# A change to a kernel

A Trainium2 kernel in raw Bass. Each change is traced through the code before it is run; then its result is given, and at the end why.

## The inputs

From the reference program:

~~~python
kernel_name = 'mk_cond_seq_d2_seqx_r2_1227d1'
~~~

The reference program's inputs, by name, type and shape:

~~~text
x: float32 [16, 512, 512]
condB_t: float32 [16]
itok_B_0_7: int32 [16]
L0_cond_W1: float32 [128, 512]
L0_cond_b1: float32 [512]
L0_cond_W2: float32 [512, 512]
L0_cond_b2: float32 [512]
L0_cond_Wsc: float32 [512, 512]
L0_cond_bsc: float32 [512]
L0_cond_Wsh: float32 [512, 512]
L0_cond_bsh: float32 [512]
L0_cond_gamma: float32 [512, 512]
L0_cond_beta: float32 [512, 512]
L0_cond_W_in: float32 [512, 512]
L0_cond_b_in: float32 [512]
L0_cond_W_out: float32 [512, 512]
L0_cond_b_out: float32 [512]
L1_cond_Wi: float32 [8, 512, 2048]
L1_cond_bi: float32 [8, 2048]
L1_cond_Wo: float32 [8, 2048, 512]
L1_cond_bo: float32 [8, 512]
L1_cond_gamma: float32 [8, 512]
L1_cond_beta: float32 [8, 512]
~~~

## The kernel

This version passes the check below. Parts that the changes do not touch are left out, as marked.

~~~python
from contextlib import ExitStack
import numpy as np
import concourse.bass as bass
from concourse import mybir
P = 128
F32 = mybir.dt.float32
F32R = mybir.dt.float32r
I32 = mybir.dt.int32
ACT = mybir.ActivationFunctionType
ALU = mybir.AluOpType
AXIS_X = mybir.AxisListType.X
B, S, D = 16, 512, 512
EMB = 128
EXPERTS, HID = 8, 2048
DC = D // P
ST = S // P
HT = HID // P
STEPS = B * HT
FIRST_PAIR = 2
LAG = 2
LAST = 5
EPS_A = 1e-5
EPS_B = 1e-12
# ... lines 24 to 27 left out
ROUND = float(3 << 22)
PI_BELOW = 3.1415925
X_STATS, X_TOTALS, X_CENTRE, X_AFFINE, X_SILU, X_SPLIT, W_IN = range(7)
A_TOTALS, A_CENTRE, A_AFFINE, A_SILU, A_SPLIT, W_OUT, BO = range(7, 14)
STAGE_AT = {X_STATS: (-3,), X_TOTALS: (-1,), X_CENTRE: (-1,), X_AFFINE: (0,), X_SILU: (0,),
# ... lines 33 to 39 left out
STATS_FIRST = 1
BO_FIRST = 1
R_EVAC, R_STATS, R_CENTRE, R_OUT = 2, 6, 11, 12
TURN_AT = {2: (0, 1), 3: (1, 6), 4: (6, 11), 5: (11, 16)}
TURN_AT_0 = {2: (0, 3), 5: (3, 5), 7: (5, 9), 8: (9, 13), 9: (13, 16)}
BLOCK = 32
QUADS = [(h, s) for h in range(P // BLOCK) for s in range(P // BLOCK)]
def turn_of(b, which):
    return 2 * b + which
def splits_before(turn):
    return (DC - 1) * min(turn, 2) + DC * max(turn - 2, 0)
def splits_of(b, which, c):
    return splits_before(turn_of(b, which)) + (c if b == 0 else c + 1)
def block_a_due(k, stage):
    for b in range(1, B):
        for m, at in enumerate((STAGE_AT_1 if b == 1 else STAGE_AT)[stage]):
            if k == HT * (b - 1) + at:
                yield b, m
def last_norm_due(k, at):
    b, rest = divmod(k - at, HT)
    if rest == 0 and 0 <= b - 1 < B - 1:
        yield b - 1
def const_columns():
    half = EMB // 2
    step = np.float32(-np.log(10000.0) / (half - 1))
    freq = np.exp((np.arange(half, dtype=np.float32) * step).astype(np.float64)).astype(np.float32)
    turns = np.repeat(np.float32([0.0, 0.25]), half)
    radians = np.repeat(np.float32([0.0, np.pi / 2]), half)
    return np.stack([np.concatenate([freq, freq]), turns, radians], axis=1).astype(np.float32)
def build(nc, xT, itok, head, W1, W2, cond_w, bias_rows, affine, W_in, W_out,
          expert_w, expert_bi, expert_rows, mv_dram, y):
    ctx = ExitStack()
    with ctx:
        def sb(name, shape, dt=F32):
            return ctx.enter_context(nc.sbuf_tensor(name, shape, dt))
        def ps(name):
            return ctx.enter_context(nc.psum_tensor(name, [P, 512], F32))
        def sem(name):
            return ctx.enter_context(nc.semaphore(name))
        affine_sb = sb("affine_sb", [P, DC, 2, S])
# ... lines 80 to 82 left out
        work = sb("work", [P, DC, S])
# ... lines 84 to 87 left out
        NSTAGE = 3
        stage = sb("stage", [P, NSTAGE, 2, 2, 512])
        NWI, NWO = 2, 3
# ... lines 91 to 95 left out
        NG = 3
        g_hi = sb("g_hi", [P, NG, S], F32R)
        g_lo = sb("g_lo", [P, NG, S], F32R)
        EXTRA = STEPS - LAST + NG
        def of_k(ring, slots, extra, part):
            def at(k):
                if k < EXTRA:
                    return ring[:, k % slots, :]
                return extra[:, 2 * (k - EXTRA) + part, :]
            return at
# ... lines 106 to 119 left out
        cond_sb = sb("cond_sb", [P, DC, 2, BLOCK])
        bn = sb("bn", [P, DC, 6])
        mean_less = sb("mean_less", [P, DC])
        mv = sb("mv", [P, 2, 2])
        mv_all = sb("mv_all", [P, 2, P, 2])
        mean_bn = sb("mean_bn", [P, 2, 6])
        mean_all = sb("mean_all", [P, 4, 2])
        var_sum = sb("var_sum", [P, 2])
        var_part = sb("var_part", [P, 2])
        rstd_all = sb("rstd", [P, 4])
        minus_half = sb("minus_half", [P, ST])
        average = sb("average", [P, P])
        dev = sb("dev", [P, 2, 2])
        bn_r = sb("bn_r", [P, ST, 6])
        mv_r = sb("mv_r", [P, ST, 2])
        ve_r = sb("ve_r", [P, ST])
        rstd_r = sb("rstd_r", [P, ST])
        w1_raw = g_sb[:, 0, :]
        t_sb, cc, small_sb = head_sb[:, 0:B], head_sb[:, B:B + 3], head_sb[:, B + 3:]
        b_in = small_sb[:, BIN:BIN + DC]
        w2_raw = stage[:, 0].rearrange("p a b n -> p (a b) n")
        def cond_raw(m):
            return stage[:, 1 + m // 2, m % 2].rearrange("p h (c n) -> p (h c) n", n=2 * P)
        b2_row, bcond_row = (x_sb[1][0:1, a:b, :].rearrange("p c n -> p (c n)") for a, b in ((0, 1), (1, 3)))
        ones = rows[0:1, 0, :]
        w_raw = [r_sb, x2_turned]
        out_acc = [ps(f"out_acc{n}") for n in range(ST)]
        hid_ps = [ps(f"hid_ps{n}") for n in range(2)]
        blk_ps = [ps(f"blk_ps{n}") for n in range(2)]
# ... lines 149 to 154 left out
        ld_w_in = [sem(f"ld_w_in{c}") for c in range(DC)]
        ld_w_out = sem("ld_w_out")
# ... lines 157 to 165 left out
        s_m1turn = sem("s_m1turn")
        s_pad, s_ones = sem("s_pad"), sem("s_ones")
        s_zero, s_average = sem("s_zero"), sem("s_average")
        s_whi, s_wlo = sem("s_whi"), [sem("s_wlo0"), sem("s_wlo1")]
        s_wlopool = sem("s_wlopool")
        s_avg = sem("s_avg")
        s_dev, s_mean0, s_sq, s_var0 = sem("s_dev"), sem("s_mean0"), sem("s_sq"), sem("s_var0")
        s_half = sem("s_half")
        s_bn, s_bnbias = sem("s_bn"), sem("s_bnbias")
        s_mv = sem("s_mv")
        st_mv = sem("st_mv")
        ld_mv = sem("ld_mv")
        s_mean_bn, s_var_sum = sem("s_mean_bn"), sem("s_var_sum")
        s_mean = sem("s_mean")
        s_ve, s_ve2 = sem("s_ve"), sem("s_ve2")
        s_stat = sem("s_stat")
        s_cen, s_aff = sem("s_cen"), sem("s_aff")
        s_silu, s_hhi = sem("s_silu"), sem("s_hhi")
        s_hlo = sem("s_hlo")
        s_blk = sem("s_blk")
# ... lines 186 to 196 left out
        s_r, s_rbn, s_rmv, s_rcen, s_rout = (sem(f"s_r{n}") for n in ("", "bn", "mv", "cen", "out"))
        s_rve, s_rstd = sem("s_rve"), sem("s_rstd")
        ticks = range(STEPS + LAG)
        def mean_var(b, which):
            return mean_all[:, 2 * (b % 2) + which, :]
        def mean(b, which):
            return mean_var(b, which)[:, 0:1]
        def rstd(b, which):
            return rstd_all[:, 2 * (b % 2) + which:2 * (b % 2) + which + 1]
        def block_bank(b, which, m):
            if b:
                return blk_ps[m % 2]
            return cond_bank[m] if which else out_acc[m]
        cond_bank = hid_ps + blk_ps
        stat_bank = [out_acc[0], blk_ps[1]]
        m1_bank, m2_bank = out_acc[2], out_acc[3]
        def half(t, h):
            return t[:, h * (DC // 2):(h + 1) * (DC // 2), :].rearrange("p c n -> p (c n)")
        block = ctx.enter_context(nc.Block())
        @block.sync
        def _(sp):
            def load(dst, src, done):
                sp.dma_start(dst, src).then_inc(done, 16)
            def load_cond(c):
                load(cond_raw(c).rearrange("p c n -> p (c n)"), cond_w[c], ld_cond[c])
            def load_affine(c):
                load(affine_sb[:, c], affine[c].rearrange("a p n -> p a n"), ld_affine[c])
            def load_w_in(c):
                load(w_raw[0][:, c, :], W_in[c * P:(c + 1) * P, :], ld_w_in[c])
# ... lines 226 to 244 left out
            def load_x(b):
                if b >= 2:
                    sp.wait_ge(s_turn, len(QUADS) * (b - 1))
                else:
                    sp.wait_ge(s_blk, DC)
                load(x_sb[b % 2][:, :, :], xT[b].rearrange("(c p) n -> p c n", p=P), ld_x[b % 2])
            def load_pair(p, expert):
                slot = p % NSTAGE
                if p < NSTAGE:
                    if p:
                        sp.wait_ge(s_mmcond, 2 * p)
                    else:
                        sp.wait_ge(s_mm2, 1)
                else:
                    sp.wait_ge(s_wolo, 2 * (p - NSTAGE) + 2)
                src = expert_w[bass.ds(expert, 1), p % (HT // 2)].rearrange("e p n -> p (e n)")
                sp.dma_start(stage[:, slot].rearrange("p a b n -> p (a b n)"), src) \
                  .then_inc(ld_stage[slot], 16)
            def load_bi(b, expert):
                if b >= 2:
                    sp.wait_ge(s_ghi, HT * (b - 1))
                    sp.wait_ge(s_bo, DC * (b - 1))
                sp.dma_start(bi_sb[:, b % 2, :], expert_bi[bass.ds(expert, 1)]
                             .rearrange("e p n -> p (e n)")).then_inc(ld_bi[b % 2], 16)
            def load_rows(b, expert):
                if b >= 1:
                    sp.wait_ge(s_rout, ST * b)
                sp.dma_start(rows[:, :, :].rearrange("p a n -> p (a n)"),
                             expert_rows[bass.ds(expert, 1), :].to_broadcast([P, 2 * D])) \
                  .then_inc(ld_rows, 16)
            def store_y(b):
                sp.wait_ge(s_rout, ST * (b + 1))
                sp.dma_start(y[b].rearrange("(s p) n -> p s n", p=P), r_sb[:, :, :]) \
                  .then_inc(st_y, 16)
# ... lines 279 to 303 left out
        def _(pe):
            def strips(bank, src, w, width, start=False, stop=False):
                for j in range(P // BLOCK):
                    last = pe.matmul(bank[BLOCK * j:BLOCK * (j + 1), 0:width], src, w(j),
                                     start=start, stop=stop)
                return last
            zeros = x2_hi[0][:, 0, :]
            def keep_warm(bank, n):
                for _ in range(n):
                    pe.matmul(bank[:, :], zeros[:, 0:P], zeros, start=True, stop=True)
            def average_of(which, col, src):
                cols = src.shape[1]
                pe.matmul(stat_bank[which][:, col:col + cols], average[:, :], src,
                          start=True, stop=True).then_inc(s_avg, 1)
            def of_w(w):
                split = w.rearrange("p (c j q) -> p j c q", j=P // BLOCK, q=BLOCK)
                return lambda j: split[:, j]
            def of_cond(w):
                return lambda j: w[:, j * 2 * BLOCK:(j + 1) * 2 * BLOCK]
            def scale_shift_bias(c):
                bias = bcond_row[:, 2 * P * c:2 * P * (c + 1)]
                strips(cond_bank[c], ones[:, 0:BLOCK], of_cond(bias), 2 * BLOCK, start=True)
            def scale_shift(c):
                pe.wait_ge(ld_cond[c], 16)
                for k in range(DC):
                    last = strips(cond_bank[c], m2[:, k, :], of_cond(cond_raw(c)[:, k, :]), 2 * BLOCK,
                                  stop=(k == DC - 1))
                last.then_inc(s_mmcond, 1)
            def w2_half(h):
                pe.wait_ge(ld_w2[h], 16)
                for k in range(h * (DC // 2), (h + 1) * (DC // 2)):
                    last = strips(m2_bank, m1[:, k, :], of_w(w2_raw[:, k, :]), P, stop=(k == DC - 1))
                return last
# ... lines 337 to 340 left out
            pe.wait_ge(s_sin, 1)
            strips(m1_bank, enc_sin[:, :], of_w(w1_raw), P, start=True, stop=True).then_inc(s_mm1, 1)
            keep_warm(hid_ps[0], 9)
            pe.wait_ge(s_ones, 1)
            pe.wait_ge(ld_bias, 16)
            strips(m2_bank, ones[:, 0:BLOCK], of_w(b2_row), P, start=True)
            pe.wait_ge(s_average, 1)
            pe.wait_ge(s_mv, 1)
            average_of(0, 0, mv[:, 0, 0:1])
            pe.wait_ge(s_pad, 2)
            pe.wait_ge(s_m1, DC)
            w2_half(0)
            scale_shift_bias(0)
            scale_shift_bias(1)
            pe.wait_ge(s_sq, 1)
            average_of(0, 1, dev[:, 0, 1:2])
            w2_half(1).then_inc(s_mm2, 1)
            scale_shift_bias(2)
            scale_shift_bias(3)
            keep_warm(out_acc[1], 3)
            pe.wait_ge(s_m2, 1)
            scale_shift(0)
            keep_warm(out_acc[1], 6)
            def three(dst, w, xs, start=False, stop=False):
                for i, (wp, xp) in enumerate(((0, 0), (0, 1), (1, 0))):
                    last = pe.matmul(dst, w[wp], xs[xp], start=start and i == 0, stop=stop and i == 2)
                return last
            def block_products(b, which, m, c):
                cols = slice(m * P, (m + 1) * P)
                return three(block_bank(b, which, m)[:, :],
                             (w_hi[which][:, c, cols], w_lo[which][:, c, cols]),
                             (h_hi[:, c, :], h_lo[:, c, :]), start=(c == 0), stop=(c == DC - 1))
            def first_products(which, m, c):
                cols = slice(m * P, (m + 1) * P)
                bank = block_bank(0, which, m)[:, :]
                if c == 0:
                    if m == 0:
                        pe.wait_ge(ld_w_out if which else ld_w_in[0], 16)
                        pe.wait_ge(s_silu, DC * which + 1)
                    return pe.matmul(bank, w_raw[which][:, 0, cols], work[:, 0, :], start=True, stop=False)
                stop = c == DC - 1
                if m == 0:
                    pe.wait_ge(s_hhi, splits_of(0, which, c))
                    if which and c < DC - 1:
                        pe.wait_ge(s_wlopool, c)
                    else:
                        pe.wait_ge(s_wlo[which], 1 if which else c)
                pe.matmul(bank, w_hi[which][:, c, cols], h_hi[:, c, :], start=False, stop=False)
                pe.matmul(bank, w_lo[which][:, c, cols], h_hi[:, c, :], start=False, stop=False)
                if m == 0:
                    pe.wait_ge(s_hlo, splits_of(0, which, c))
                last = pe.matmul(bank, w_hi[which][:, c, cols], h_lo[:, c, :], start=False, stop=stop)
                if stop:
                    last.then_inc(s_blk, 1)
                return last
# ... lines 396 to 410 left out
            def up(k):
                b, i = divmod(k, HT)
                pe.wait_ge(s_wilo, k + 1)
                if k >= 2:
                    pe.wait_ge(s_ghi, k - 1)
                for c in range(DC):
                    if i == 0:
                        pe.wait_ge(s_x2lo, DC * b + c + 1)
                    last = three(hid_ps[k % 2][:, :], (wi_hi[:, k % NWI, c, :], wi_lo[:, k % NWI, c, :]),
                                 (x2_hi[b % 2][:, c, :], x2_lo[b % 2][:, c, :]),
                                 start=(c == 0), stop=(c == DC - 1))
                last.then_inc(s_up, 1)
            def down(k, tiles=range(ST)):
# ... lines 424 to 426 left out
                for s in tiles:
                    if i == 0 and b >= 1:
                        pe.wait_ge(s_r, ST * (b - 1) + s + 1)
                    cols = slice(s * P, (s + 1) * P)
                    last = three(out_acc[s][:, :], (g_hi_of(k)[:, cols], g_lo_of(k)[:, cols]),
                                 (wo_hi_of(k), wo_lo_of(k)),
                                 start=(i == 0), stop=(i == HT - 1))
                    if i == HT - 1 and s < ST - 1:
                        last.then_inc(s_acc, 1)
                return last
            for c in range(DC):
                for m in range(DC):
                    first_products(0, m, c)
                    if m == (0 if c else 1) and c + 1 < DC:
                        scale_shift(c + 1)
            keep_warm(blk_ps[0], 4)
            pe.wait_ge(s_mv, turn_of(0, 1) + 1)
            average_of(1, 0, mv[:, 1, 0:1])
            keep_warm(blk_ps[0], 3)
            pe.wait_ge(s_sq, 2)
            average_of(1, 1, dev[:, 1, 1:2])
            keep_warm(blk_ps[0], 10)
            for c in range(DC // 2):
                for m in range(DC):
                    first_products(1, m, c)
            for m in range(DC):
                for c in range(DC // 2, DC):
                    first_products(1, m, c)
            for k in ticks:
# ... lines 456 to 468 left out
        def _(act):
            def copy(out, in_):
                return act.activation(out, in_, ACT.Copy)
            def load_table(function):
                act.activation(table_use[:, :], cc[:, 0:1], function)
            act.wait_ge(s_enc, 8)
            act.activation(enc_sin[:, 0:B], enc[:, 3, :], ACT.Sin).then_inc(s_sin, 1)
            load_table(ACT.Silu)
            act.wait_ge(ld_head, 16)
            act.wait_ge(s_m1turn, 1)
            for m in range(DC):
                act.activation(m1[:, m, 0:B], m1_raw[:, m, 0:B], ACT.Silu,
                               bias=small_sb[:, B1 + m:B1 + m + 1]).then_inc(s_m1, 1)
            def w_hi_part(n, c):
                act.wait_ge(ld_w_out if n else ld_w_in[c], 16)
                copy(w_hi[n][:, c, :], w_raw[n][:, c, :]).then_inc(s_whi, 1)
            def wi_hi_part(k):
                slot = k // 2 % NSTAGE
                act.wait_ge(ld_stage[slot], 16 * (k // 2 // NSTAGE + 1))
                if k >= NWI:
                    act.wait_ge(s_up, k - NWI + 1)
                copy(wi_hi[:, k % NWI].rearrange("p c n -> p (c n)"), stage[:, slot, k % 2, 0, :]) \
                    .then_inc(s_wihi, 1)
            def wo_hi_part(k):
                slot = k // 2 % NSTAGE
                if NWO <= k < EXTRA:
                    act.wait_ge(s_down, k - NWO + 1)
                copy(wo_hi_of(k), stage[:, slot, k % 2, 1, :]).then_inc(s_wohi, 1)
            def gelu(k):
                b, i = divmod(k, HT)
                if i == 0:
                    act.wait_ge(ld_bi[b % 2], 16 * (b // 2 + 1))
                act.wait_ge(s_up, k + 1)
                if k >= 2:
                    act.wait_ge(s_glo, k - 1)
                act.activation(g_sb[:, k % 2, :], hid_ps[k % 2][:, :], ACT.Gelu,
                               bias=bi_sb[:, b % 2, i:i + 1]).then_inc(s_gelu, 1)
                if NG <= k < EXTRA:
                    act.wait_ge(s_down, k - NG + 1)
                act.activation(g_hi_of(k), hid_ps[k % 2][:, :], ACT.Gelu,
                               bias=bi_sb[:, b % 2, i:i + 1]).then_inc(s_ghi, 1)
            def silu(b, which, c):
                at = work[:, c, :]
                if turn_of(b, which) == 0:
                    act.wait_ge(s_cond, c + 1)
                act.wait_ge(s_aff, DC * turn_of(b, which) + c + 1)
                act.activation(at, at, ACT.Silu, scale=cond_sb[:, c, 0, b:b + 1],
                               bias=cond_sb[:, c, 1, b:b + 1]).then_inc(s_silu, 1)
            def h_hi_part(b, which, c):
                if turn_of(b, which):
                    act.wait_ge(s_blk, DC * turn_of(b, which))
                act.wait_ge(s_silu, DC * turn_of(b, which) + c + 1)
                copy(h_hi[:, c, :], work[:, c, :]).then_inc(s_hhi, 1)
            def a_evac(b, m):
                act.wait_ge(s_blk, DC * turn_of(b, 0) + m + 1)
                act.activation(work[:, m, :], block_bank(b, 0, m)[:, :], ACT.Identity,
                               bias=small_sb[:, BIN + m:BIN + m + 1]).then_inc(s_a, 1)
            def x2_hi_part(b, m):
                if m == 0 and b >= 2:
                    act.wait_ge(s_up, HT * (b - 1))
                act.wait_ge(s_x2, DC * b + m + 1)
                copy(x2_hi[b % 2][:, m, :], x_sb[b % 2][:, m, :]).then_inc(s_x2hi, 1)
            def bo_part(b, m):
                act.wait_ge(s_x2lo, DC * b + m + 1)
                if m == 0:
                    act.wait_ge(ld_bi[b % 2], 16 * (b // 2 + 1))
                xm = x_sb[b % 2][:, m, :]
                act.activation(xm, xm, ACT.Identity, bias=bi_sb[:, b % 2, HT + m:HT + m + 1]) \
                   .then_inc(s_bo, 1)
            silu(0, 0, 0)
            for c in range(1, DC):
                w_hi_part(0, c)
                silu(0, 0, c)
                h_hi_part(0, 0, c)
            for c in range(1, DC):
                w_hi_part(1, c)
            w_hi_part(0, 0)
            w_hi_part(1, 0)
            for k in range(FIRST_PAIR):
                wi_hi_part(k)
                wo_hi_part(k)
            silu(0, 1, 0)
            for c in range(1, DC):
                silu(0, 1, c)
# ... lines 553 to 583 left out
        def _(dve):
            def lo_part(out, full, hi):
                return dve.tensor_tensor(out, full, hi.bitcast(F32), ALU.subtract)
            def stats(b, which, m):
                turn = turn_of(b, which)
                if (b, which) == (0, 0):
                    dve.wait_ge(ld_first[m], 16)
                elif b == 0:
                    dve.wait_ge(s_blk, m + 1)
                elif which:
                    dve.wait_ge(s_a, DC * (b - 1) + m + 1)
                else:
                    dve.wait_ge(ld_x[b % 2], 16 * ((b + 1) // 2))
                if turn >= 1:
                    dve.wait_ge(s_mv, turn)
                if (b, which) == (0, 1):
                    src = block_bank(0, 0, m)[:, :]
                else:
                    src = (work if which else x_sb[b % 2])[:, m, :]
                dve.bn_stats(bn[:, m, :], src).then_inc(s_bn, 1)
                if m == DC - 1:
                    dve.wait_ge(s_bn, DC * (turn + 1))
                    if (b, which) == (0, 1):
                        means = bn[:, :, 1:6:3]
                        dve.tensor_tensor(means, means, b_in.unsqueeze(2).to_broadcast([P, DC, 2]), ALU.add) \
                           .then_inc(s_bnbias, 1)
                        dve.wait_ge(s_bnbias, 1)
                    dve.bn_aggr(mv[:, which, :], bn[:, :, :]).then_inc(s_mv, 1)
            def totals(b, which):
                turn = turn_of(b, which) - 2
                both = mv_all[:, which, :, :]
                dve.wait_ge(ld_mv, 16 * (turn + 1))
                dve.bn_stats(mean_bn[:, which, :], both[:, :, 0]).then_inc(s_mean_bn, 1)
                dve.tensor_reduce(var_sum[:, which:which + 1], both[:, :, 1], AXIS_X, ALU.add) \
                   .then_inc(s_var_sum, 1)
                dve.wait_ge(s_mean_bn, turn + 1)
                dve.bn_aggr(mean_var(b, which), mean_bn[:, which, :]).then_inc(s_mean, 1)
            def first_mean(which):
                bank = stat_bank[which]
                dve.wait_ge(s_avg, 2 * which + 1)
                dve.tensor_tensor(dev[:, which, 0:1], mv[:, which, 0:1], bank[:, 0:1], ALU.subtract) \
                   .then_inc(s_dev, 1)
                if which:
                    dve.tensor_tensor(mean_less[:, :], bank[:, 0:1].to_broadcast([P, DC]), b_in, ALU.subtract) \
                       .then_inc(s_mean0, 1)
                else:
                    dve.tensor_copy(mean(0, which), bank[:, 0:1]).then_inc(s_mean0, 1)
                dve.wait_ge(s_dev, which + 1)
                dve.scalar_tensor_tensor(out=dev[:, which, 1:2], in0=dev[:, which, 0:1],
                                         scalar=dev[:, which, 0:1], in1=mv[:, which, 1:2],
                                         op0=ALU.mult, op1=ALU.add).then_inc(s_sq, 1)
            def first_var(which):
                dve.wait_ge(s_avg, 2 * which + 2)
                dve.tensor_scalar(mean_var(0, which)[:, 1:2], stat_bank[which][:, 1:2], EPS_A, None,
                                  ALU.add).then_inc(s_var0, 1)
            def centre(b, which, c):
                if b == 0:
                    dve.wait_ge(s_mean0, which + 1)
                else:
                    dve.wait_ge(s_mean, turn_of(b, which) - 1)
                if (b, which) == (0, 0):
                    dve.wait_ge(ld_affine[c], 16)
                else:
                    dve.wait_ge(s_hlo, splits_before(turn_of(b, which)))
                if (b, which) == (0, 1):
                    src = block_bank(0, 0, c)[:, :]
                else:
                    src = (work if which else x_sb[b % 2])[:, c, :]
                dve.scalar_tensor_tensor(out=work[:, c, :], in0=src,
                                         scalar=mean_less[:, c:c + 1] if (b, which) == (0, 1) else mean(b, which),
                                         in1=affine_sb[:, c, 0, :], op0=ALU.subtract, op1=ALU.mult) \
                   .then_inc(s_cen, 1)
            def affine(b, which, c):
                at = work[:, c, :]
                if (b, which, c) == (0, 0, 0):
                    dve.wait_ge(ld_beta0, 16)
                dve.wait_ge(s_stat, turn_of(b, which) + 1)
                dve.wait_ge(s_cen, DC * turn_of(b, which) + c + 1)
                dve.scalar_tensor_tensor(out=at, in0=at, scalar=rstd(b, which),
                                         in1=affine_sb[:, c, 1, :], op0=ALU.mult, op1=ALU.add) \
                   .then_inc(s_aff, 1)
            def h_lo_part(b, which, c):
                dve.wait_ge(s_hhi, splits_of(b, which, c))
                lo_part(h_lo[:, c, :], work[:, c, :], h_hi[:, c, :]).then_inc(s_hlo, 1)
            def x2_evac(b, m):
                dve.wait_ge(s_blk, DC * turn_of(b, 1) + m + 1)
                xm = x_sb[b % 2][:, m, :]
                bank = block_bank(b, 1, m)
                dve.scalar_tensor_tensor(out=xm, in0=bank[:, :],
                                         scalar=small_sb[:, BOUT + m:BOUT + m + 1], in1=xm,
                                         op0=ALU.add, op1=ALU.add).then_inc(s_x2, 1)
            def x2_lo_part(b, m):
                dve.wait_ge(s_x2hi, DC * b + m + 1)
                lo_part(x2_lo[b % 2][:, m, :], x_sb[b % 2][:, m, :], x2_hi[b % 2][:, m, :]) \
                    .then_inc(s_x2lo, 1)
            def turn(b, q):
                h, s = QUADS[q]
                if q == 0:
                    dve.wait_ge(s_bo, DC * (b + 1))
                    if b >= 1:
                        dve.wait_ge(s_r, ST * b)
                    else:
                        dve.wait_ge(s_wlo[1], 2)
                quad = lambda t, n: t[BLOCK * n:BLOCK * (n + 1)]
                src = quad(x_sb[b % 2], h).rearrange("p c (t q j) -> p c t q j", q=P // BLOCK, j=BLOCK)
                dst = quad(x2_turned, s).rearrange("p t (c q j) -> p c t q j", q=P // BLOCK, j=BLOCK)
                dve.transpose(dst[:, :, :, h, :], src[:, :, :, s, :]).then_inc(s_turn, 1)
            def gelu_lo_part(k):
                dve.wait_ge(s_ghi, k + 1)
                lo_part(g_lo_of(k), g_sb[:, k % 2, :], g_hi_of(k)).then_inc(s_glo, 1)
            def wi_lo_part(k):
                dve.wait_ge(s_wihi, k + 1)
                lo_part(wi_lo[:, k % NWI].rearrange("p c n -> p (c n)"),
                        stage[:, k // 2 % NSTAGE, k % 2, 0, :],
                        wi_hi[:, k % NWI].rearrange("p c n -> p (c n)")).then_inc(s_wilo, 1)
            def wo_lo_part(k):
                dve.wait_ge(s_wohi, k + 1)
                lo_part(wo_lo_of(k), stage[:, k // 2 % NSTAGE, k % 2, 1, :], wo_hi_of(k)) \
                    .then_inc(s_wolo, 1)
            def r_evac(b, s):
                if b >= 1:
                    dve.wait_ge(st_y, 16 * b)
                dve.wait_ge(s_turn, len(QUADS) * (b + 1))
                if s < ST - 1:
                    dve.wait_ge(s_acc, (ST - 1) * b + s + 1)
                else:
                    dve.wait_ge(s_down, HT * (b + 1))
                dve.tensor_tensor(r_sb[:, s, :], out_acc[s][:, :], x2_turned[:, s, :], ALU.add) \
                   .then_inc(s_r, 1)
            def r_stats(b, s):
                dve.wait_ge(s_r, ST * b + s + 1)
                dve.bn_stats(bn_r[:, s, :], r_sb[:, s, :]).then_inc(s_rbn, 1)
            def r_mean_var(b, s):
                dve.wait_ge(s_rbn, ST * b + s + 1)
                dve.bn_aggr(mv_r[:, s, :], bn_r[:, s, :]).then_inc(s_rmv, 1)
            def r_guard(b, s):
                dve.wait_ge(s_rmv, ST * b + s + 1)
                dve.tensor_scalar(ve_r[:, s:s + 1], mv_r[:, s, 1:2], EPS_B, None, ALU.add).then_inc(s_rve, 1)
            def r_centre(b, s):
                dve.wait_ge(ld_rows, 16 * (b + 1))
                dve.wait_ge(s_rmv, ST * b + s + 1)
                dve.scalar_tensor_tensor(out=r_sb[:, s, :], in0=r_sb[:, s, :],
                                         scalar=mv_r[:, s, 0:1], in1=rows[:, 0, :],
                                         op0=ALU.subtract, op1=ALU.mult).then_inc(s_rcen, 1)
            def r_out(b, s):
                dve.wait_ge(s_rstd, ST * b + s + 1 if b == B - 1 else ST * (b + 1))
                dve.wait_ge(s_rcen, ST * b + s + 1)
                dve.scalar_tensor_tensor(out=r_sb[:, s, :], in0=r_sb[:, s, :],
                                         scalar=rstd_r[:, s:s + 1], in1=rows[:, 1, :],
                                         op0=ALU.mult, op1=ALU.add).then_inc(s_rout, 1)
            dve.memset(minus_half[:, :], -0.5).then_inc(s_half, 1)
            dve.memset(average[:, :], 1.0 / P).then_inc(s_average, 1)
            dve.wait_ge(ld_head, 16)
            ang, tmp, turns, red = (enc[:, n, :] for n in range(4))
            dve.tensor_scalar(ang, t_sb[:, :], 5000.0, cc[:, 0:1], ALU.mult, ALU.mult).then_inc(s_enc, 1)
            dve.wait_ge(s_enc, 1)
            dve.tensor_scalar(tmp, ang, float(1 / (2 * np.pi)), cc[:, 1:2], ALU.mult, ALU.add) \
               .then_inc(s_enc, 1)
            dve.wait_ge(s_enc, 2)
            dve.tensor_scalar(turns, tmp, ROUND, ROUND, ALU.add, ALU.subtract).then_inc(s_enc, 1)
            for n, (part, src) in enumerate(((TURN_1, ang), (TURN_2, red), (TURN_3, red))):
                dve.wait_ge(s_enc, 3 + n)
                dve.scalar_tensor_tensor(out=red, in0=turns, scalar=-part, in1=src,
                                         op0=ALU.mult, op1=ALU.add).then_inc(s_enc, 1)
            dve.wait_ge(s_enc, 6)
            dve.tensor_scalar(tmp, red, cc[:, 2:3], PI_BELOW, ALU.add, ALU.min).then_inc(s_enc, 1)
            dve.wait_ge(s_enc, 7)
            dve.tensor_scalar(red, tmp, -PI_BELOW, None, ALU.max).then_inc(s_enc, 1)
            def w_lo_part(n, c, his):
                dve.wait_ge(s_whi, his)
                lo_part(w_lo[n][:, c, :], w_raw[n][:, c, :], w_hi[n][:, c, :]).then_inc(s_wlo[n], 1)
            def cond_turn(c):
                dve.wait_ge(s_mmcond, c + 1)
                dve.transpose(cond_sb[:, c].rearrange("p k r -> p (k r)"), cond_bank[c][:, 0:2 * BLOCK]) \
                   .then_inc(s_cond, 1)
            dve.wait_ge(s_mm1, 1)
            dve.transpose(m1_raw[:, :, :].rearrange("p c r -> p (c r)"), m1_bank[:, 0:P]).then_inc(s_m1turn, 1)
            for m in range(DC):
                stats(0, 0, m)
            first_mean(0)
            first_var(0)
            dve.wait_ge(s_mm2, 1)
            dve.transpose(m2[:, :, :].rearrange("p c r -> p (c r)"), m2_bank[:, 0:P]).then_inc(s_m2, 1)
            centre(0, 0, 0)
            cond_turn(0)
            affine(0, 0, 0)
            centre(0, 0, 1)
# ... lines 771 to 780 left out
            affine(0, 0, 3)
            cond_turn(3)
            w_lo_part(0, 3, 3)
            h_lo_part(0, 0, 3)
            for m in range(DC):
                stats(0, 1, m)
            first_mean(1)
            first_var(1)
            centre(0, 1, 0)
            affine(0, 1, 0)
            centre(0, 1, 1)
            affine(0, 1, 1)
            centre(0, 1, 2)
            affine(0, 1, 2)
# ... lines 795 to 860 left out
        def _(pool):
            def spread(b, which):
                turn = turn_of(b, which) - 2
                pool.wait_ge(s_mv, turn_of(b, which) + 1)
                pool.dma_start(mv_dram[turn].rearrange("(p a) -> p a", a=2), mv[:, which, :]) \
                    .then_inc(st_mv, 16)
                pool.wait_ge(st_mv, 16 * (turn + 1))
                pool.dma_start(mv_all[:, which, :, :].rearrange("p a n -> p (a n)"),
                               mv_dram[turn:turn + 1, :].to_broadcast([P, 2 * P])) \
                    .then_inc(ld_mv, 16)
            def power(b, which, ve):
                pool.tensor_tensor(rstd(b, which), ve, minus_half[:, 0:1], ALU.pow).then_inc(s_stat, 1)
            def first_rstd(which):
                pool.wait_ge(s_var0, which + 1)
                power(0, which, mean_var(0, which)[:, 1:2])
            def norm_rstd(b, which):
                turn = turn_of(b, which) - 2
                pool.wait_ge(s_var_sum, turn + 1)
                pool.tensor_scalar(var_part[:, 0:1], var_sum[:, which:which + 1], 1.0 / P, EPS_A,
                                   ALU.mult, ALU.add).then_inc(s_ve, 1)
                pool.wait_ge(s_mean, turn + 1)
                pool.wait_ge(s_ve, turn + 1)
                pool.tensor_tensor(var_part[:, 1:2], var_part[:, 0:1], mean_var(b, which)[:, 1:2],
                                   ALU.add).then_inc(s_ve2, 1)
                pool.wait_ge(s_ve2, turn + 1)
                power(b, which, var_part[:, 1:2])
            def norm_stats(b, which):
                spread(b, which)
                norm_rstd(b, which)
            def row_rstd(b, s, n):
                pool.wait_ge(s_rve, ST * b + s + n)
                pool.tensor_tensor(rstd_r[:, s:s + n], ve_r[:, s:s + n], minus_half[:, 0:n], ALU.pow) \
                    .then_inc(s_rstd, n)
            def row_stats(b):
                pool.wait_ge(s_rmv, ST * (b + 1))
                pool.tensor_scalar(ve_r[:, :], mv_r[:, :, 1], 1.0, EPS_B, ALU.mult, ALU.add) \
                    .then_inc(s_rve, ST)
                row_rstd(b, 0, ST)
            pool.memset(x2_hi[0][:, 0, :].bitcast(F32), 0.0).then_inc(s_zero, 1)
            pool.memset(enc_sin[:, B:], 0.0).then_inc(s_pad, 1)
            pool.memset(m1[:, :, B:], 0.0).then_inc(s_pad, 1)
            pool.memset(ones, 1.0).then_inc(s_ones, 1)
            pool.wait_ge(s_half, 1)
            first_rstd(0)
            for c in range(1, DC - 1):
                pool.wait_ge(s_whi, DC - 1 + c)
                pool.tensor_tensor(w_lo[1][:, c, :], w_raw[1][:, c, :], w_hi[1][:, c, :].bitcast(F32),
                                   ALU.subtract).then_inc(s_wlopool, 1)
            first_rstd(1)
            norm_stats(1, 0)
# ... lines 911 to 920 left out
def pack_experts(Wi, Wo):
    wi = Wi.reshape(EXPERTS, DC, P, HT, P).transpose(0, 3, 2, 1, 4).reshape(EXPERTS, HT, P, D)
    wo = Wo.reshape(EXPERTS, HT, P, D)
    both = np.concatenate([wi, wo], axis=3).reshape(EXPERTS, HT // 2, 2, P, 2 * D)
    return np.ascontiguousarray(both.transpose(0, 1, 3, 2, 4).reshape(EXPERTS, HT // 2, P, 4 * D))
def kernel(**inputs):
# ... lines 927 to 929 left out
    A = {name[8:]: value for name, value in a.items() if name.startswith("L0_cond_")}
    E = {name[8:]: value for name, value in a.items() if name.startswith("L1_cond_")}
    def columns(v):
        return v.reshape(-1, P).T
    def chunks(w):
        return w.reshape(DC, P, D).transpose(1, 0, 2).reshape(P, DC * D)
# ... lines 936 to 955 left out
    args = {name[3:]: nc.dram_tensor(name, value.shape, mybir.dt.from_np(value.dtype),
                                     kind="ExternalInput").ap() for name, value in arrays.items()}
    args["y"] = nc.dram_tensor("out_y", (B, S, D), F32, kind="ExternalOutput").ap()
    args["mv_dram"] = nc.dram_tensor("mv_dram", (2 * B, 2 * P), F32, kind="Internal").ap()
# ... lines 960 to 963 left out
~~~

## The check

Each version is built for the chip and then run in the instruction-level simulator with its race detector on. The run must end, and the outputs must be finite and agree with the reference within bounds. A version can fail by a data race, a semaphore race, a deadlock, NaN or inf, wrong values, a read of memory that it has not written, or a refusal by the build. The simulator fills memory that was never written with NaN and refuses most reads of bytes that still belong to an earlier tile.

## Change 1, to the kernel above

~~~diff
--- before.py
+++ after.py
@@ -43,6 +43,7 @@
 TURN_AT = {2: (0, 1), 3: (1, 6), 4: (6, 11), 5: (11, 16)}
 TURN_AT_0 = {2: (0, 3), 5: (3, 5), 7: (5, 9), 8: (9, 13), 9: (13, 16)}
 BLOCK = 32
+HALVES = [slice(0, S // 2), slice(S // 2, S)]
 QUADS = [(h, s) for h in range(P // BLOCK) for s in range(P // BLOCK)]
 def turn_of(b, which):
     return 2 * b + which
@@ -129,7 +130,11 @@
         rstd_all = sb("rstd", [P, 4])
         minus_half = sb("minus_half", [P, ST])
         average = sb("average", [P, P])
-        dev = sb("dev", [P, 2, 2])
+        minus_average = sb("minus_average", [P, P])
+        eps_columns = sb("eps_columns", [P, 2])
+        minus_ref = sb("minus_ref", [P, 1])
+        bias_less = sb("bias_less", [P, DC])
+        dev = sb("dev", [P, 2])
         bn_r = sb("bn_r", [P, ST, 6])
         mv_r = sb("mv_r", [P, ST, 2])
         ve_r = sb("ve_r", [P, ST])
@@ -171,6 +176,8 @@
         s_avg = sem("s_avg")
         s_dev, s_mean0, s_sq, s_var0 = sem("s_dev"), sem("s_mean0"), sem("s_sq"), sem("s_var0")
         s_half = sem("s_half")
+        s_ref, s_minusref, s_biasless = sem("s_ref"), sem("s_minusref"), sem("s_biasless")
+        s_affhalf, s_siluhalf = sem("s_affhalf"), sem("s_siluhalf")
         s_bn, s_bnbias = sem("s_bn"), sem("s_bnbias")
         s_mv = sem("s_mv")
         st_mv = sem("st_mv")
@@ -311,10 +318,21 @@
             def keep_warm(bank, n):
                 for _ in range(n):
                     pe.matmul(bank[:, :], zeros[:, 0:P], zeros, start=True, stop=True)
-            def average_of(which, col, src):
+            def average_of(col, src, by=average, start=True, stop=True, bank=stat_bank[0]):
                 cols = src.shape[1]
-                pe.matmul(stat_bank[which][:, col:col + cols], average[:, :], src,
-                          start=True, stop=True).then_inc(s_avg, 1)
+                return pe.matmul(bank[:, col:col + cols], by[:, :], src, start=start, stop=stop)
+            def minus_reference():
+                pe.wait_ge(s_average, 2)
+                pe.wait_ge(s_ones, 3)
+                pe.wait_ge(s_bn, DC + 1)
+                average_of(3, bn[:, 0, 1:2], minus_average, stop=False, bank=stat_bank[1])
+                average_of(3, b_in[:, 0:1], minus_average, start=False, bank=stat_bank[1]).then_inc(s_ref, 1)
+            def second_averages():
+                average_of(0, eps_columns[:, :], stop=False, bank=stat_bank[1])
+                keep_warm(blk_ps[0], 4)
+                pe.wait_ge(s_sq, 2)
+                average_of(0, mv[:, 1, :], start=False, bank=stat_bank[1])
+                average_of(2, mv[:, 1, 0:1], minus_average, bank=stat_bank[1]).then_inc(s_avg, 1)
             def of_w(w):
                 split = w.rearrange("p (c j q) -> p j c q", j=P // BLOCK, q=BLOCK)
                 return lambda j: split[:, j]
@@ -346,14 +364,14 @@
             strips(m2_bank, ones[:, 0:BLOCK], of_w(b2_row), P, start=True)
             pe.wait_ge(s_average, 1)
             pe.wait_ge(s_mv, 1)
-            average_of(0, 0, mv[:, 0, 0:1])
+            average_of(0, mv[:, 0, 0:1]).then_inc(s_avg, 1)
             pe.wait_ge(s_pad, 2)
             pe.wait_ge(s_m1, DC)
             w2_half(0)
             scale_shift_bias(0)
             scale_shift_bias(1)
             pe.wait_ge(s_sq, 1)
-            average_of(0, 1, dev[:, 0, 1:2])
+            average_of(1, dev[:, 1:2]).then_inc(s_avg, 1)
             w2_half(1).then_inc(s_mm2, 1)
             scale_shift_bias(2)
             scale_shift_bias(3)
@@ -370,14 +388,18 @@
                 return three(block_bank(b, which, m)[:, :],
                              (w_hi[which][:, c, cols], w_lo[which][:, c, cols]),
                              (h_hi[:, c, :], h_lo[:, c, :]), start=(c == 0), stop=(c == DC - 1))
+            def first_chunk(which, m, n):
+                if m == 0:
+                    if n == 0:
+                        pe.wait_ge(ld_w_out if which else ld_w_in[0], 16)
+                        pe.wait_ge(s_siluhalf, which + 1)
+                    else:
+                        pe.wait_ge(s_silu, DC * which + 1)
+                pe.matmul(block_bank(0, which, m)[:, HALVES[n]], w_raw[which][:, 0, m * P:(m + 1) * P],
+                          work[:, 0, HALVES[n]], start=(n == 0), stop=False)
             def first_products(which, m, c):
                 cols = slice(m * P, (m + 1) * P)
                 bank = block_bank(0, which, m)[:, :]
-                if c == 0:
-                    if m == 0:
-                        pe.wait_ge(ld_w_out if which else ld_w_in[0], 16)
-                        pe.wait_ge(s_silu, DC * which + 1)
-                    return pe.matmul(bank, w_raw[which][:, 0, cols], work[:, 0, :], start=True, stop=False)
                 stop = c == DC - 1
                 if m == 0:
                     pe.wait_ge(s_hhi, splits_of(0, which, c))
@@ -434,19 +456,24 @@
                     if i == HT - 1 and s < ST - 1:
                         last.then_inc(s_acc, 1)
                 return last
-            for c in range(DC):
+            for n in range(len(HALVES)):
                 for m in range(DC):
+                    first_chunk(0, m, n)
+                    if (n, m) == (1, 1):
+                        scale_shift(1)
+            for c in range(1, DC):
+                for m in range(DC):
+                    if (c, m) == (DC - 1, DC - 1):
+                        minus_reference()
                     first_products(0, m, c)
-                    if m == (0 if c else 1) and c + 1 < DC:
+                    if m == 0 and c + 1 < DC:
                         scale_shift(c + 1)
-            keep_warm(blk_ps[0], 4)
-            pe.wait_ge(s_mv, turn_of(0, 1) + 1)
-            average_of(1, 0, mv[:, 1, 0:1])
-            keep_warm(blk_ps[0], 3)
-            pe.wait_ge(s_sq, 2)
-            average_of(1, 1, dev[:, 1, 1:2])
-            keep_warm(blk_ps[0], 10)
-            for c in range(DC // 2):
+            second_averages()
+            keep_warm(blk_ps[0], 8)
+            for n in range(len(HALVES)):
+                for m in range(DC):
+                    first_chunk(1, m, n)
+            for c in range(1, DC // 2):
                 for m in range(DC):
                     first_products(1, m, c)
             for m in range(DC):
@@ -508,12 +535,16 @@
                 act.activation(g_hi_of(k), hid_ps[k % 2][:, :], ACT.Gelu,
                                bias=bi_sb[:, b % 2, i:i + 1]).then_inc(s_ghi, 1)
             def silu(b, which, c):
-                at = work[:, c, :]
                 if turn_of(b, which) == 0:
                     act.wait_ge(s_cond, c + 1)
+                args = dict(scale=cond_sb[:, c, 0, b:b + 1], bias=cond_sb[:, c, 1, b:b + 1])
+                at = work[:, c, :]
+                if (b, c) == (0, 0):
+                    act.wait_ge(s_affhalf, which + 1)
+                    act.activation(at[:, HALVES[0]], at[:, HALVES[0]], ACT.Silu, **args).then_inc(s_siluhalf, 1)
+                    at = at[:, HALVES[1]]
                 act.wait_ge(s_aff, DC * turn_of(b, which) + c + 1)
-                act.activation(at, at, ACT.Silu, scale=cond_sb[:, c, 0, b:b + 1],
-                               bias=cond_sb[:, c, 1, b:b + 1]).then_inc(s_silu, 1)
+                act.activation(at, at, ACT.Silu, **args).then_inc(s_silu, 1)
             def h_hi_part(b, which, c):
                 if turn_of(b, which):
                     act.wait_ge(s_blk, DC * turn_of(b, which))
@@ -542,7 +573,11 @@
                 h_hi_part(0, 0, c)
             for c in range(1, DC):
                 w_hi_part(1, c)
+            act.wait_ge(s_ref, 1)
+            copy(minus_ref[:, :], stat_bank[1][:, 3:4]).then_inc(s_minusref, 1)
             w_hi_part(0, 0)
+            act.wait_ge(s_minusref, 1)
+            act.activation(bias_less[:, :], b_in, ACT.Identity, bias=minus_ref[:, 0:1]).then_inc(s_biasless, 1)
             w_hi_part(1, 0)
             for k in range(FIRST_PAIR):
                 wi_hi_part(k)
@@ -605,8 +640,9 @@
                     dve.wait_ge(s_bn, DC * (turn + 1))
                     if (b, which) == (0, 1):
                         means = bn[:, :, 1:6:3]
-                        dve.tensor_tensor(means, means, b_in.unsqueeze(2).to_broadcast([P, DC, 2]), ALU.add) \
-                           .then_inc(s_bnbias, 1)
+                        dve.wait_ge(s_biasless, 1)
+                        dve.tensor_tensor(means, means, bias_less[:, :].unsqueeze(2).to_broadcast([P, DC, 2]),
+                                          ALU.add).then_inc(s_bnbias, 1)
                         dve.wait_ge(s_bnbias, 1)
                     dve.bn_aggr(mv[:, which, :], bn[:, :, :]).then_inc(s_mv, 1)
             def totals(b, which):
@@ -618,24 +654,29 @@
                    .then_inc(s_var_sum, 1)
                 dve.wait_ge(s_mean_bn, turn + 1)
                 dve.bn_aggr(mean_var(b, which), mean_bn[:, which, :]).then_inc(s_mean, 1)
-            def first_mean(which):
-                bank = stat_bank[which]
-                dve.wait_ge(s_avg, 2 * which + 1)
-                dve.tensor_tensor(dev[:, which, 0:1], mv[:, which, 0:1], bank[:, 0:1], ALU.subtract) \
-                   .then_inc(s_dev, 1)
-                if which:
-                    dve.tensor_tensor(mean_less[:, :], bank[:, 0:1].to_broadcast([P, DC]), b_in, ALU.subtract) \
-                       .then_inc(s_mean0, 1)
-                else:
-                    dve.tensor_copy(mean(0, which), bank[:, 0:1]).then_inc(s_mean0, 1)
-                dve.wait_ge(s_dev, which + 1)
-                dve.scalar_tensor_tensor(out=dev[:, which, 1:2], in0=dev[:, which, 0:1],
-                                         scalar=dev[:, which, 0:1], in1=mv[:, which, 1:2],
+            def first_mean():
+                bank = stat_bank[0]
+                dve.wait_ge(s_avg, 1)
+                dve.tensor_tensor(dev[:, 0:1], mv[:, 0, 0:1], bank[:, 0:1], ALU.subtract).then_inc(s_dev, 1)
+                dve.tensor_copy(mean(0, 0), bank[:, 0:1]).then_inc(s_mean0, 1)
+                dve.wait_ge(s_dev, 1)
+                dve.scalar_tensor_tensor(out=dev[:, 1:2], in0=dev[:, 0:1], scalar=dev[:, 0:1], in1=mv[:, 0, 1:2],
                                          op0=ALU.mult, op1=ALU.add).then_inc(s_sq, 1)
-            def first_var(which):
-                dve.wait_ge(s_avg, 2 * which + 2)
-                dve.tensor_scalar(mean_var(0, which)[:, 1:2], stat_bank[which][:, 1:2], EPS_A, None,
+            def first_var():
+                dve.wait_ge(s_avg, 2)
+                dve.tensor_scalar(mean_var(0, 0)[:, 1:2], stat_bank[0][:, 1:2], EPS_A, None,
                                   ALU.add).then_inc(s_var0, 1)
+            def second_squares():
+                dve.wait_ge(s_mv, turn_of(0, 1) + 1)
+                dve.scalar_tensor_tensor(out=mv[:, 1, 1:2], in0=mv[:, 1, 0:1], scalar=mv[:, 1, 0:1],
+                                         in1=mv[:, 1, 1:2], op0=ALU.mult, op1=ALU.add).then_inc(s_sq, 1)
+            def second_mean_var():
+                bank = stat_bank[1]
+                dve.wait_ge(s_avg, 3)
+                dve.tensor_scalar(mean_var(0, 1)[:, 1:2], bank[:, 0:1], bank[:, 2:3], bank[:, 1:2],
+                                  ALU.mult, ALU.add).then_inc(s_var0, 1)
+                dve.tensor_tensor(mean_less[:, :], bank[:, 0:1].to_broadcast([P, DC]), bias_less[:, :],
+                                  ALU.subtract).then_inc(s_mean0, 1)
             def centre(b, which, c):
                 if b == 0:
                     dve.wait_ge(s_mean0, which + 1)
@@ -654,14 +695,18 @@
                                          in1=affine_sb[:, c, 0, :], op0=ALU.subtract, op1=ALU.mult) \
                    .then_inc(s_cen, 1)
             def affine(b, which, c):
-                at = work[:, c, :]
+                at, beta = work[:, c, :], affine_sb[:, c, 1, :]
                 if (b, which, c) == (0, 0, 0):
                     dve.wait_ge(ld_beta0, 16)
                 dve.wait_ge(s_stat, turn_of(b, which) + 1)
                 dve.wait_ge(s_cen, DC * turn_of(b, which) + c + 1)
-                dve.scalar_tensor_tensor(out=at, in0=at, scalar=rstd(b, which),
-                                         in1=affine_sb[:, c, 1, :], op0=ALU.mult, op1=ALU.add) \
-                   .then_inc(s_aff, 1)
+                if (b, c) == (0, 0):
+                    dve.scalar_tensor_tensor(out=at[:, HALVES[0]], in0=at[:, HALVES[0]], scalar=rstd(b, which),
+                                             in1=beta[:, HALVES[0]], op0=ALU.mult, op1=ALU.add) \
+                       .then_inc(s_affhalf, 1)
+                    at, beta = at[:, HALVES[1]], beta[:, HALVES[1]]
+                dve.scalar_tensor_tensor(out=at, in0=at, scalar=rstd(b, which), in1=beta,
+                                         op0=ALU.mult, op1=ALU.add).then_inc(s_aff, 1)
             def h_lo_part(b, which, c):
                 dve.wait_ge(s_hhi, splits_of(b, which, c))
                 lo_part(h_lo[:, c, :], work[:, c, :], h_hi[:, c, :]).then_inc(s_hlo, 1)
@@ -733,6 +778,7 @@
                                          op0=ALU.mult, op1=ALU.add).then_inc(s_rout, 1)
             dve.memset(minus_half[:, :], -0.5).then_inc(s_half, 1)
             dve.memset(average[:, :], 1.0 / P).then_inc(s_average, 1)
+            dve.memset(minus_average[:, :], -1.0 / P).then_inc(s_average, 1)
             dve.wait_ge(ld_head, 16)
             ang, tmp, turns, red = (enc[:, n, :] for n in range(4))
             dve.tensor_scalar(ang, t_sb[:, :], 5000.0, cc[:, 0:1], ALU.mult, ALU.mult).then_inc(s_enc, 1)
@@ -760,8 +806,8 @@
             dve.transpose(m1_raw[:, :, :].rearrange("p c r -> p (c r)"), m1_bank[:, 0:P]).then_inc(s_m1turn, 1)
             for m in range(DC):
                 stats(0, 0, m)
-            first_mean(0)
-            first_var(0)
+            first_mean()
+            first_var()
             dve.wait_ge(s_mm2, 1)
             dve.transpose(m2[:, :, :].rearrange("p c r -> p (c r)"), m2_bank[:, 0:P]).then_inc(s_m2, 1)
             centre(0, 0, 0)
@@ -784,8 +830,8 @@
             h_lo_part(0, 0, 3)
             for m in range(DC):
                 stats(0, 1, m)
-            first_mean(1)
-            first_var(1)
+            second_squares()
+            second_mean_var()
             centre(0, 1, 0)
             affine(0, 1, 0)
             centre(0, 1, 1)
@@ -900,6 +946,8 @@
             pool.memset(enc_sin[:, B:], 0.0).then_inc(s_pad, 1)
             pool.memset(m1[:, :, B:], 0.0).then_inc(s_pad, 1)
             pool.memset(ones, 1.0).then_inc(s_ones, 1)
+            pool.memset(eps_columns[:, 0:1], 0.0).then_inc(s_ones, 1)
+            pool.memset(eps_columns[:, 1:2], EPS_A).then_inc(s_ones, 1)
             pool.wait_ge(s_half, 1)
             first_rstd(0)
             for c in range(1, DC - 1):
~~~

### Trace

1. The diff, hunk by hunk:
- `HALVES`: two 256-column slices.
- SBUF: adds `minus_average` [P,P], `eps_columns` [P,2], `minus_ref`, `bias_less`; `dev` becomes [P,2].
- Semaphores `s_ref`, `s_minusref`, `s_biasless`, `s_affhalf`, `s_siluhalf`.
- PE: `average_of` with chosen bank and flags; `minus_reference` writes `stat_bank[1]` column 3; `second_averages` writes columns 0:2, then column 2.
- PE: chunk 0 of both first products splits into column halves (`first_chunk`); the loops are reordered.
- ACT: `silu` for (0,·,0) is halved; it adds the copy to `minus_ref` and the activation to `bias_less`.
- DVE: the bias in `stats(0,1,3)` becomes `bias_less`; `second_squares` and `second_mean_var` replace `first_mean(1)` and `first_var(1)`; `affine` is halved; one memset is added.
- Pool: two memsets of `eps_columns`.

2. New constants. PE waits `s_average` 2 and `s_ones` 3 in `minus_reference`. DVE increments `s_average` twice, and Pool increments `s_ones` three times, each count from a single engine. The old waits at 1 still mean the first memset. `eps_columns` is first read in `second_averages`, after the `s_ones` 3 wait on the same queue. Written before read.

3. Half chunks. `first_chunk(0, m, 0)` has start=True and writes columns 0:256, clearing the bits of the whole bank. `first_chunk(0, m, 1)` has start=False on 256:512, where the bits are clear, so it overwrites. The Trainium skill's PSUM page states this: start clears bits over the whole 2 KiB bank, not data. Chunks c=1..3 then accumulate over 512 columns. The n=0 chunks read `work[:, 0, 0:256]` after `s_siluhalf` >= 1; n=1 waits `s_silu` >= 1, which ACT gives after the second half. `s_silu` and `s_aff` still rise by 4 a turn, so later waits keep their values.

4. Does chunk n=0 touch banks still being read? Banks are `out_acc[0..3]`, with earlier reads by DVE of the statistics, m1 and m2. `s_siluhalf` 1 follows `s_affhalf` 1, from `affine(0,0,0)`, which stands behind those DVE reads in a strict FIFO. For which=1, `block_bank(0,1,3)` is `blk_ps[1]`; `s_siluhalf` 2 needs `s_affhalf` 2, behind `second_mean_var` on DVE and behind the `minus_ref` copy on ACT. Those accesses are ordered.

5. `scale_shift(1)` now sits at (n,m)=(1,1); `scale_shift(2)` and `(3)` sit at c=1 and c=2, m=0. `s_siluhalf` 1 and `s_silu` 1 need only `s_cond` 1, so PE reaches `scale_shift(1)`. For c=1, `s_hhi` 1 needs `s_cond` 2, already issued. No cycle.

6. Could `minus_reference` hang? It is called at (c,m)=(3,3) and waits `s_bn` >= 5, the bn_stats of `stats(0,1,0)`. That needs `s_blk` >= 1, incremented by `first_products(0,0,3)` three products earlier. ACT waits `s_ref` only after `h_hi_part(0,0,3)` and `w_hi_part(1,3)`, which PE needs sooner. DVE waits `s_biasless` at m=3 after `s_blk` 4, and neither depends on anything later on DVE. The chain PE `s_ref` → ACT `s_minusref` → `s_biasless` → DVE runs through. DVE's left-out lines between chunks are not judged.

7. Values. Column 3 is -(average of bn mean) - (average of b_in): the second matmul, start=False, adds where the first set the bit. `bias_less` = b_in - ref. The means become shifted means, bn_aggr gives their mean and variance, and `second_squares` turns the variance into E[x²] in place after `s_mv` 2. Columns 0:2 start as (0, EPS_A), then add averages of mean and E[x²]. Column 2 with start=True clears bits but leaves data in 0:2. The variance is column0 × column2 + column1 = EPS + E[x²] - mean². `mean_less` = mean - `bias_less` centres the raw bank correctly. Pointer scalars in PSUM do not count as a second PSUM tensor input, so the operands are legal.

8. `bn` race? PE reads `bn[:, 0, 1:2]`, then DVE rewrites the means. The rewrite waits `s_biasless`, downstream of `s_ref`, which rides on the second matmul; matmuls complete in program order. Likewise `cond_turn(3)`, which reads `blk_ps[1]`, stands in front of the bn_stats that gives `s_bn` 5, so column 3 is written after it.

9. Who reads `blk_ps[1]` after column 3 is written? ACT: `act.wait_ge(s_ref, 1)` then `copy(minus_ref[:, :], stat_bank[1][:, 3:4]).then_inc(s_minusref, 1)`. What does PE do after the increment of `s_ref`? It issues `first_products(0, 3, 3)` into `out_acc[3]`: m is 3, so no waits are inside. Then `second_averages()` opens with `average_of(0, eps_columns[:, :], stop=False, bank=stat_bank[1])`, a write to `blk_ps[1]` columns 0:2 over all 128 partitions. Between `s_ref` and that matmul PE has no wait of any kind. `s_minusref` is awaited only by ACT.

10. Does another wait order them? `pe.wait_ge(s_sq, 2)` would: `s_sq` 2 follows `s_biasless`, which follows the ACT copy. But it stands after the eps matmul and the four `keep_warm` matmuls, so it covers only the later two writes. ACT may also reach the copy late, since `w_hi_part(1, c)` for c=1..3 comes first. Thus the PE write and the ACT read of the same bank and quadrants are unordered. Byte ranges differ: column 3 against columns 0:2. The PSUM page of the Trainium skill says that two engines on one bank and quadrant at once collide even on disjoint columns, and that guarding must be by bank. The three matmuls between make simultaneous access depend on timing, but they are no ordering.

11. Remaining places: `second_mean_var` reads `blk_ps[1]` after `s_avg` 3, and PE next writes that bank after `s_siluhalf` 2. The `keep_warm` writes go to `blk_ps[0]`, whose reader `cond_turn(2)` is in front of `s_hhi` 3, which PE has awaited. Space grows by about 540 bytes per partition; the total cannot be formed.

12. Weighing: no value, hang or legality fault was found. The one fault is the eps matmul into `blk_ps[1]` against ACT's copy from the same bank, with no semaphore from the copy to PE before it. The forecast is that the race detector reports a PSUM bank conflict; the doubt is only whether disjoint columns are reported.

Verdict before the run: it fails with a data race (chance of passing: 14 in 100).

### Result

The version failed with a data race.

~~~text
PsumBankConflict: PSUM bank conflict (core 0): Activation READ(blk_ps1) and the earlier PE WRITE(blk_ps1) both use PSUM bank 7, partitions 0-31, and nothing orders them: the earlier instruction is PE instruction #178 and engine Activation is only synchronized with PE instructions through #174.
Prior Instruction I-1473 :  PE Matmult out=[dt.float32@blk_ps1_set:[[512, 128], [1, 2]]] in=[dt.float32@eps_columns_set:[[2, 128], [1, 2]], dt.float32@average_set:[[128, 128], [1, 128]]] start_tensor_calc=True stop_tensor_calc=False tile_size=(128, 128) tile_position=(0, 0) 
Current Instruction I-10589 : ACT Activation wait:S[s_ref]>=1 out=[dt.float32@minus_ref_set:[[1, 128], [1, 1]]] in=[dt.float32@blk_ps1_set+3:[[512, 128], [1, 1]], 0, 1, 0] func=ActivationFunctionType.Copy  update:S[s_minusref]++1
~~~

## Trying a fix

Steps 9 and 10 found it: PE #178 is the `eps_columns` matmul into `blk_ps1` (bank 7), the Activation read is the `minus_ref` copy, and `s_ref` synchronizes only through #174. PE must await that copy's `s_minusref` before its write.

~~~diff
--- before.py
+++ after.py
@@ -329,4 +329,5 @@
                 average_of(3, b_in[:, 0:1], minus_average, start=False, bank=stat_bank[1]).then_inc(s_ref, 1)
             def second_averages():
+                pe.wait_ge(s_minusref, 1)
                 average_of(0, eps_columns[:, :], stop=False, bank=stat_bank[1])
                 keep_warm(blk_ps[0], 4)
~~~

The wait puts ACT's read of `blk_ps[1]` before every write in `second_averages`. It closes no cycle: the copy needs `s_ref`, which PE has already issued, and earlier ACT work that PE's first products mostly await anyway. `s_minusref` rises once, so its count is safe, and no space is added. What remains is a fault hidden by the first one, in the shifted variance or in left-out lines. Chance of passing: 88 in 100.

The patched version passed the check.

The run confirms that PE's wait on `s_minusref` removes the conflict, and the check finds no second fault; the patched version was not run on a chip. The patch cures the fault. It gives up the overlap of the eps matmul and the following `keep_warm(blk_ps[0], 4)` with ACT's copy. Another place to mend is the eps matmul's position: moved behind `pe.wait_ge(s_sq, 2)`, it would need no new wait.

## Why change 1 failed

The rule goes by bank and 32-partition quadrant, not by column; it comes from the PSUM page of the Trainium skill. Before the change DVE read `stat_bank[1]` between PE's two writes, and `pe.wait_ge(s_sq, 2)` stood before the second one.

The run on a chip could go wrong too: where the accesses overlap, that page states an error notification and mostly wrong data for the reader. Whether they would overlap in time was not run.

The trace in hindsight. The forecast was right; steps 9 and 10 decided it.

Step 5 is false in "`s_siluhalf` 1 and `s_silu` 1 need only `s_cond` 1": `silu` also waits `s_affhalf` 1 and `s_aff` 1. Neither depends on `scale_shift(1)`, since `cond_turn(0)` is the only `cond_turn` call in front of `affine(0,0,0)`, so the step's conclusion stands.

The result settles step 12's doubt: disjoint columns of one bank are reported. Step 6 named left-out DVE lines and left them unjudged; the patched version passed with them in place. Its clause "which PE needs sooner" holds for `h_hi_part(0, 0, 3)` but not for `w_hi_part(1, 3)`: PE first reads `w_hi[1]` chunk 3 in `first_products(1, m, 3)`, after `minus_reference`. That part waits only for `ld_w_out`, so the step's conclusion is not changed by it.

To carry over. When a small result is parked in spare columns of a PSUM bank for another engine to read, check that every access by another engine to that bank and quadrant, the producer's next write included, is ordered against the read, not merely that the columns differ.
